# A change to a kernel

A Trainium2 kernel in Tile. Each change is traced through the code before it is run; then its result is given, and at the end why.

## The inputs

The reference program's inputs, by name, type and shape:

~~~text
x: float32 [4, 512, 256]
ctx_1024: float32 [4, 1601, 256]
L0_xattn_gamma_media: float32 [256]
L0_xattn_beta_media: float32 [256]
L0_xattn_gamma_lat: float32 [256]
L0_xattn_beta_lat: float32 [256]
L0_xattn_Wq: float32 [256, 1024]
L0_xattn_bq: float32 [1024]
L0_xattn_Wkv: float32 [256, 2048]
L0_xattn_bkv: float32 [2048]
L0_xattn_Wo: float32 [1024, 256]
L0_xattn_bo: float32 [256]
L0_ffn_w_router: float32 [256, 8]
L0_ffn_w1: float32 [8, 256, 1024]
L0_ffn_w2: float32 [8, 1024, 256]
L0_ffn_bias: float32 [1, 1, 256]
L1_xattn_Wq: float32 [256, 256]
L1_xattn_Wk: float32 [256, 256]
L1_xattn_Wv: float32 [256, 256]
L1_ffn_W1: float32 [8, 256, 1024]
L1_ffn_b1: float32 [8, 1024]
L1_ffn_W2: float32 [8, 1024, 256]
L1_ffn_b2: float32 [8, 256]
L1_ffn_Wr: float32 [256, 8]
L1_ffn_br: float32 [8]
~~~

## The kernel

This version passes the check below. Parts that the changes do not touch are left out, as marked.

~~~python
# ... lines 1 to 4 stand in the diff
from concourse._compat import with_exitstack
from concourse.masks import make_identity
F32 = mybir.dt.float32
I32 = mybir.dt.int32
AF = mybir.ActivationFunctionType
ALU = mybir.AluOpType
AX = mybir.AxisListType
PSUM = bass.MemoryType.PSUM
DRAM = bass.MemoryType.DRAM
P = 128
B, S, D = 4, 512, 256
M = 1601
NT = S // P
NX = B * NT
DC = D // P
# ... lines 20 to 22 left out
L = S + M
NJ = -(-L // P)
NM = -(-M // P)
TAIL = M - (NM - 1) * P
NB = -(-L // P)
# ... lines 28 to 30 left out
HG = P // DH1
E, FF = 8, 1024
FC = FF // P
CAP = 2 * B * S // E
SLOTS = E * CAP
CT = CAP // P
NOWHERE = 65536.0
T = B * S
G = 256
GR = G // P
# ... lines 41 to 47 stand in the diff
WIDE = WB2 + FC
def rows_of(i, n, tail):
    return tail if i == n - 1 else P
# ... lines 51 to 56 stand in the diff
    make_identity(nc, ident)
    flip = [0]
    def evacuate(dst, src):
# ... lines 60 to 64 left out
    def ln_moments(pool, src, n, tail=P, mv=None, some=None):
        if mv is None:
            mv = pool.tile([P, n, 2], F32, tag=f"mv{n}", name="mv")
            if tail < P:
                nc.vector.memset(mv, 1.0)
        for i in some or range(n):
            r = rows_of(i, n, tail)
            st = pool.tile([P, 6], F32, tag="bnst", name="st")
            nc.vector.bn_stats(st[:r], src[:r, i, :])
            nc.vector.bn_aggr(mv[:r, i, :], st[:r])
# ... lines 75 to 85 stand in the diff
        nc.vector.tensor_tensor(t, t, ve, ALU.mult)
        nc.vector.tensor_scalar(t, t, -0.5, 1.5, ALU.mult, ALU.add)
        nc.vector.tensor_tensor(rs, rs, t, ALU.mult)
        return mv, rs
    def ln_apply(dst, src, mv, rs, i, r=P):
        nc.vector.tensor_scalar(
            dst[:r, i, :], src[:r, i, :], mv[:r, i, 0:1], rs[:r, i : i + 1], ALU.subtract, ALU.mult
        )
    def layernorm(pool, dst, src, n):
        mv, rs = ln_stats(pool, src, n)
        for i in range(n):
            ln_apply(dst, src, mv, rs, i)
    def transposed(psum, tag, dst, src, n):
        for c in range(DC):
            tp = psum.tile([P, 4, P], F32, tag=tag, name="tp")
            for i in range(n):
                nc.tensor.transpose(tp[:, i, :], src[:, i, c * P : (c + 1) * P], ident)
            evacuate(dst[:, c, :], tp.rearrange("p i q -> p (i q)")[:, : n * P])
    x = [const.tile([P, NT, D], F32, name=f"x{b}") for b in range(B)]
# ... lines 105 to 107 left out
    slot_x = dram.tile([SLOTS, D], F32, name="slot_x")
    slot_y = dram.tile([SLOTS, D], F32, name="slot_y")
# ... lines 110 to 126 left out
    before = const.tile([P, P], F32, name="before")
# ... lines 128 to 139 left out
    slot = [const.tile([P, NX], I32, name=f"slot{k}") for k in range(2)]
    wr = const.tile([P, DC, E], F32, name="wr")
    bias = const.tile([P, D], F32, name="bias")
    def route(b, rt, psum, tag):
        xn = rt.tile([P, NT, D], F32, tag="xn", name="xn")
# ... lines 145 to 149 left out
        def spread(t):
            return t.unsqueeze(2).to_broadcast([P, NT, E])
# ... lines 152 to 155 left out
        def choose():
# ... lines 157 to 202 left out
            for k in range(2):
                off, at, mine = small("off"), small("at"), wide("mine")
                nc.vector.tensor_tensor(mine, hot[k], ps, ALU.mult)
                nc.vector.tensor_reduce(off, mine, AX.X, ALU.add)
                nc.vector.scalar_tensor_tensor(at, chosen[k], float(CAP), off, ALU.mult, ALU.add)
                nc.vector.tensor_scalar(off, off, float(CAP), NOWHERE, ALU.is_ge, ALU.mult)
                nc.vector.tensor_tensor(at, at, off, ALU.add)
                nc.vector.tensor_copy(slot[k][:, mine_b], at)
        def send():
            for t in range(NT):
                for k in range(2):
                    j = b * NT + t
                    nc.gpsimd.indirect_dma_start(
                        out=slot_x[:, :],
                        out_offset=bass.IndirectOffsetOnAxis(ap=slot[k][:, j : j + 1], axis=0),
                        in_=xn[:, t, :],
                        in_offset=None,
                        bounds_check=SLOTS - 1,
                        oob_is_err=False,
                    )
# ... lines 223 to 245 stand in the diff
                nc.vector.scalar_tensor_tensor(
                    xs, got[2 * t + k], prob[k][:, j : j + 1], xs, ALU.mult, ALU.add
                )
# ... lines 249 to 252 left out
    number_i = const.tile([P, NG], I32, name="number_i")
    nc.gpsimd.iota(number_i, pattern=[[1, NG]], base=0, channel_multiplier=0)
    number = const.tile([P, NG], F32, name="number")
    nc.vector.tensor_copy(number, number_i)
    full = const.tile([P, T // G], F32, name="full")
    nc.vector.tensor_scalar(full, number[:, : T // G], float(G), None, ALU.mult)
# ... lines 259 to 271 left out
    b2 = const.tile([E, D], F32, name="b2")
    def load_second():
        nc.sync.dma_start(wr2, a["Wr"].rearrange("(c p) e -> p c e", p=P))
        nc.sync.dma_start(rbias, a["br"].partition_broadcast(P))
        nc.sync.dma_start(b2, a["b2"])
    def clear_rows(empty):
        nc.gpsimd.memset(empty, 0.0)
        nc.gpsimd.memset(empty[:, :, D : D + 1], NOWHERE)
        for rows in (rows_a, rows_b):
            n = rows.shape[0]
            for i in range(0, n, 4 * P):
                some = rows[i : min(i + 4 * P, n), :]
                nc.sync.dma_start(
                    some.rearrange("(p r) d -> p r d", p=P), empty[:, : some.shape[0] // P, :]
                )
# ... lines 287 to 293 stand in the diff
                xb[:, t, :],
                mv[:, t, 0:1],
                rs[:, t : t + 1],
# ... lines 297 to 299 left out
            nc.vector.tensor_scalar(
                pay[:, t, D : D + 1], lane, float((b * NT + first + t) * P), None, ALU.add
            )
        xnT = two.tile([P, DC, n * P], F32, tag="xnT2", name="xnT2")
        yield
        transposed(psum, tag, xnT, pay, n)
        yield
        ps = psum.tile([P, n, E], F32, tag=tag, name="ps_l2")
# ... lines 308 to 316 left out
        def wide(name):
            return two.tile([P, n, E], F32, tag=name, name=name)
        def small(name):
# ... lines 320 to 326 stand in the diff
        nc.vector.tensor_tensor(lg, ps, rbias.unsqueeze(1).to_broadcast([P, n, E]), ALU.add)
        for t in range(n):
            nc.vector.max(top[:, t, :], lg[:, t, :])
# ... lines 330 to 341 stand in the diff
            cand, hk, ck = wide("cand2"), wide(f"hot2{k}"), small(f"ch2{k}")
            nc.vector.scalar_tensor_tensor(cand, rest, -64.0, iota[:, :n], ALU.mult, ALU.add)
            nc.vector.tensor_reduce(ck, cand, AX.X, ALU.min)
            nc.vector.tensor_tensor(hk, cand, spread(ck), ALU.is_equal)
            nc.vector.tensor_scalar(ck, ck, 64.0, None, ALU.add)
            nc.vector.tensor_tensor(rest, rest, hk, ALU.subtract)
            hot.append(hk)
            chosen.append(ck)
# ... lines 350 to 356 stand in the diff
            nc.vector.tensor_copy(earlier[:, t, :], taken2)
            nc.vector.tensor_tensor(taken2, taken2, cnt[:, t, :], ALU.add)
        ps = psum.tile([P, n, E], F32, tag=tag, name="ps_c2")
        flat = "p t e -> p (t e)"
        nc.tensor.matmul(
            ps.rearrange(flat), lhsT=before, rhs=cnt.rearrange(flat), start=True, stop=False
        )
# ... lines 364 to 370 stand in the diff
            off, place, at, out_of = small("off2"), wide("place"), small("at2"), small("out_of")
            nc.vector.tensor_tensor(place, hot[k], ps, ALU.mult)
            nc.vector.tensor_reduce(off, place, AX.X, ALU.add)
            if b < B - 1:
                for to, width, past in (
                    (place_a, G, ALU.is_ge),
                    (place_b, PLACES, ALU.is_lt),
                ):
                    nc.vector.tensor_scalar(out_of, off, float(G), NOWHERE, past, ALU.mult)
                    nc.vector.tensor_tensor(out_of, out_of, off, ALU.add)
                    nc.vector.scalar_tensor_tensor(
                        at, chosen[k], float(width), out_of, ALU.mult, ALU.add
                    )
                    nc.vector.tensor_copy(to[k][:, mine_b], at)
            else:
                nc.vector.scalar_tensor_tensor(
                    at, chosen[k], float(PLACES), off, ALU.mult, ALU.add
                )
# ... lines 389 to 394 stand in the diff
                    j = b * NT + first + t
                    nc.gpsimd.indirect_dma_start(
                        out=rows[:, :],
                        out_offset=bass.IndirectOffsetOnAxis(ap=at[k][:, j : j + 1], axis=0),
                        in_=pay[:, t, :],
                        in_offset=None,
# ... lines 401 to 425 stand in the diff
        rt = st.enter_context(tc.tile_pool(name="a_rt", bufs=1))
        two = st.enter_context(tc.tile_pool(name="a_two", bufs=2))
        ps_s = st.enter_context(tc.tile_pool(name="a_ps_s", bufs=1, space=PSUM))
        ps_t = st.enter_context(tc.tile_pool(name="a_ps_t", bufs=2, space=PSUM))
        ps_o = st.enter_context(tc.tile_pool(name="a_ps_o", bufs=1, space=PSUM))
# ... lines 431 to 438 left out
        ):
            for k, name in enumerate(names):
                nc.sync.dma_start(dst[:, k, :], a[name])
        nc.sync.dma_start(bo, a["bo"].partition_broadcast(P))
        kvin = one.tile([P, DC, NB, 4, 32], F32, name="kvin")
        nc.vector.memset(kvin[:, :, NB - 2 :, 3, :], 0.0)
        attns = [one.tile([P, LP], F32, name=f"attn{i}") for i in range(2)]
# ... lines 446 to 466 left out
        def keys_input(b, ctx_b):
            state = {}
# ... lines 469 to 472 left out
            def latents():
                state["lat"] = lat = one.tile([P, NT, D], F32, tag="lat", name="lat")
# ... lines 475 to 482 left out
            def group(src, n0, n, col, gb, tail, total):
                for c in range(DC):
                    tp = ps_t.tile([P, 4, P], F32, tag="t", name="tp")
# ... lines 486 to 493 left out
                    at = col
                    while at < col + width:
# ... lines 496 to 499 left out
                        if m <= 32:
                            to = kvin[:, c, c0, k, :m]
                        else:
                            to = kvin[:, c, c0 : c0 + m // 32, k, :]
                            of = of.rearrange("p (c i) -> p c i", i=32)
                        if c:
                            nc.scalar.activation(
# ... lines 507 to 510 left out
                                bias=gb[:, 1, c : c + 1],
# ... lines 512 to 645 left out
        ps = ps_t.tile([P, D], F32, tag="t", name="ps_bo")
# ... lines 647 to 663 left out
        later = [[] for _ in range(n_steps + 4)]
        tiles = {}
# ... lines 666 to 709 left out
                    tiles[n // 2, "of"] = (inv, h, b, t // 2)
# ... lines 711 to 717 left out
                    tiles["ps"] = ps_o.tile([P, 2 * P], F32, tag="o", name="ps_o")
# ... lines 719 to 722 left out
                            tiles["ps"],
                            tiles[p],
                            v_of[part],
                            tiles[p, "of"][1],
# ... lines 727 to 736 left out
                nc.scalar.copy(oT, tiles["ps"])
# ... lines 738 to 740 left out
    gat = ctx.enter_context(tc.tile_pool(name="gat", bufs=2 * NT))
# ... lines 742 to 746 left out
        w2 = wexp.tile([P, FC, D], F32, tag="w2", name="w2")
# ... lines 748 to 753 left out
    def keys_values(psum, tag, b, evacuate=evacuate):
# ... lines 755 to 785 left out
        steps = [lambda j0=j0: some_keys(0, j0) for j0 in range(0, M, 512)]
# ... lines 787 to 793 left out
    def expert(psum, pool, xT, w1, act):
        hT = pool.tile([P, FC, 512], F32, tag="hT", name="hT")
# ... lines 796 to 808 left out
        ps = psum.tile([P, D], F32, tag="y", name="ps_y")
# ... lines 810 to 818 left out
    with ExitStack() as st:
        two = st.enter_context(tc.tile_pool(name="b_two", bufs=2))
        rt = st.enter_context(tc.tile_pool(name="b_rt", bufs=1))
        ps_h = st.enter_context(tc.tile_pool(name="b_ps_h", bufs=3, space=PSUM))
        ps_y = st.enter_context(tc.tile_pool(name="b_ps_y", bufs=2, space=PSUM))
        ps_t = st.enter_context(tc.tile_pool(name="b_ps_t", bufs=2, space=PSUM))
        wexp = st.enter_context(tc.tile_pool(name="b_wexp", bufs=2))
# ... lines 826 to 831 left out
        kvs.append(run(keys_values(ps_h, "h", 1)))
        def gelu_tanh(dst, ps, f):
            nc.scalar.activation(dst, ps, AF.Gelu_apprx_tanh)
        def results(e, hT, w2):
            y = two.tile([P, CT, D], F32, tag="y", name="y")
            for t in range(CT):
                nc.vector.tensor_copy(y[:, t, :], expert_out(ps_y, hT, w2, t))
            nc.sync.dma_start(
                slot_y[e * CAP : (e + 1) * CAP, :].rearrange("(t p) d -> p t d", p=P), y
            )
        last = None
        for e in range(E):
            w1, w2 = w_next
            sx = two.tile([P, CT, D], F32, tag="sx", name="sx")
# ... lines 846 to 848 left out
            sxT = two.tile([P, DC, CAP], F32, tag="xT", name="sxT")
            transposed(ps_t, "t", sxT, sx, CT)
            hT = expert(ps_h, two, sxT, w1, gelu_tanh)
            if last:
                results(*last)
            last = (e, hT, w2)
# ... lines 855 to 861 stand in the diff
        two = st.enter_context(tc.tile_pool(name="c_two", bufs=2))
        six = st.enter_context(tc.tile_pool(name="c_six", bufs=6))
        ps_s = st.enter_context(tc.tile_pool(name="c_ps_s", bufs=3, space=PSUM))
        ps_o = st.enter_context(tc.tile_pool(name="c_ps_o", bufs=1, space=PSUM))
        ps_m = st.enter_context(tc.tile_pool(name="c_ps_m", bufs=1, space=PSUM))
        keyed = [one.tile([P, 2, M], F32, name=f"keyed{o}") for o in range(DC)]
        asked = [one.tile([P, 2, QH], F32, name=f"asked{i}") for i in range(3)]
        shift = [one.tile([P, 2, 2, P], F32, name=f"shift{i}") for i in range(2)]
        for t in shift + asked:
            nc.vector.memset(t, 0.0)
        for t in keyed:
            nc.scalar.activation(
                t, ones[:, 0:1].unsqueeze(1).to_broadcast([P, 2, M]), AF.Copy, scale=in_row[:, 0:1]
# ... lines 875 to 881 stand in the diff
            yield
            for o in range(DC):
                ps = ps_s.tile([P, 512], F32, tag="s", name="ps_q1")
# ... lines 885 to 893 left out
                yield
        units = []
        for b in range(B):
# ... lines 897 to 918 left out
        def maxima(u, g):
            b, o, f = units[u]
            t, k = divmod(g, HG)
            if g == 0:
                tops[u] = two.tile([P, 2, HG, HG], F32, tag="tops", name="tops")
            lo, hi = edges[k], edges[k + 1]
            q0 = f * QH + t * P
            pss = [ps_s.tile([P, 2, 512], F32, tag="s", name=f"ps_s{i}") for i in range(2)]
            for i in range(HG):
                rows = slice(i * DH1, (i + 1) * DH1)
                nc.tensor.matmul(
                    pss[i // 2][:, i % 2, : hi - lo],
                    lhsT=qTs[b][rows, o, q0 : q0 + P],
                    rhs=kvs[b][0][o][rows, lo:hi],
                    start=True,
                    stop=True,
                )
            for pair in range(2):
                nc.vector.tensor_reduce(
                    tops[u][:, t, 2 * pair : 2 * pair + 2, k],
                    pss[pair][:, :, : hi - lo],
                    AX.X,
                    ALU.max,
                )
# ... lines 943 to 952 left out
        def to_row(u):
            ps = ps_m.tile([P, 2, QH], F32, tag="m", name="ps_r")
            for pair in range(2):
                for t in range(2):
                    nc.tensor.transpose(
                        ps[:, pair, t * P : (t + 1) * P], shift[u % 2][:, t, pair, :], ident
                    )
            for r in (32, 96):
                nc.scalar.copy(asked[u % 3][r : r + 1], ps[r : r + 1])
# ... lines 962 to 984 left out
        def add_weights(u, j, pT):
            k = int(j in by_pool)
            if j in (0, by_pool[0]):
                return
            r = rows_of(j, NM, TAIL)
            to = sums[u, k][:r]
            (nc.gpsimd if k else nc.vector).tensor_tensor(to, to, pT[:r], ALU.add)
        def weigh(u, j, pT, ps):
            b, o, f = units[u]
            r = rows_of(j, NM, TAIL)
            for i in range(HG):
                h = o * HG + i
                pair, s = divmod(i, 2)
                nc.tensor.matmul(
# ... lines 999 to 1002 left out
                    stop=j == NM - 1,
                )
        def closing(u, ps):
            b, o, f = units[u]
            oT = two.tile([P, QH], F32, tag="oT", name="oT1")
            nc.scalar.copy(oT, ps)
            yield
            ps = ps_m.tile([P, QH], F32, tag="m", name="ps_n")
            for k in range(2):
                for i in range(HG):
                    pair, s = divmod(i, 2)
                    nc.tensor.matmul(
                        ps[i * DH1 : (i + 1) * DH1, :],
                        lhsT=ones[:, :DH1],
                        rhs=sums[u, k][:, s, pair * QH : (pair + 1) * QH],
# ... lines 1018 to 1024 stand in the diff
            ps = ps_m.tile([P, 2 * P + 2 * HG], F32, tag="m", name="tp_o")
            tp, tot = ps[:, : 2 * P], ps[:, 2 * P :]
            for t in range(2):
                nc.tensor.transpose(tp[:, t * P : (t + 1) * P], oT[:, t * P : (t + 1) * P], ident)
                nc.tensor.matmul(
                    tot[:, t * HG : (t + 1) * HG],
                    lhsT=by[:, t * P : (t + 1) * P],
                    rhs=ident[:, ::DH1],
# ... lines 1033 to 1039 stand in the diff
            nc.vector.tensor_tensor(
                got,
                tp.rearrange("p (h d) -> p h d", d=DH1),
                inv.unsqueeze(2).to_broadcast([P, 2 * HG, DH1]),
                ALU.mult,
            )
            xs = x[b][:, 2 * f : 2 * f + 2, o * P : (o + 1) * P]
            nc.vector.tensor_tensor(
                xs, xs, got.rearrange("p (t h) d -> p t (h d)", t=2), ALU.add
# ... lines 1049 to 1054 stand in the diff
            for k in range(count):
                put(step + k * every, lambda: next(gen, None))
# ... lines 1057 to 1080 stand in the diff
                    kvs.append(kv)
                    yield
                    for f in steps:
# ... lines 1084 to 1089 stand in the diff
            pass
# ... lines 1091 to 1132 stand in the diff
        two = st.enter_context(tc.tile_pool(name="d_two", bufs=2))
        three = st.enter_context(tc.tile_pool(name="d_three", bufs=3))
        four = st.enter_context(tc.tile_pool(name="d_four", bufs=4))
        five = st.enter_context(tc.tile_pool(name="d_five", bufs=5))
        ps_h = st.enter_context(tc.tile_pool(name="d_ps_h", bufs=3, space=PSUM))
        ps_y = st.enter_context(tc.tile_pool(name="d_ps_y", bufs=2, space=PSUM))
        ps_t = st.enter_context(tc.tile_pool(name="d_ps_t", bufs=2, space=PSUM))
        def told(rows, share_of):
            to = five.tile([P, GR], I32, tag="to", name="to")
            share = five.tile([P, GR], F32, tag="share", name="share")
            for r in range(GR):
# ... lines 1144 to 1157 stand in the diff
        def turned(rows, two=two):
            xT = two.tile([P, DC, G], F32, tag="xT2", name="xT2")
            tp = ps_t.tile([P, DC, GR, P], F32, tag="t", name="tp2")
            for c in range(DC):
                for r in range(GR):
                    nc.tensor.transpose(tp[:, c, r, :], rows[r][:, c * P : (c + 1) * P], ident)
            nc.vector.tensor_copy(xT, tp.rearrange("p c r q -> p c (r q)"))
            return xT
        def hidden(w, xT, two=two):
            hT = two.tile([P, FC, G], F32, tag="hT2", name="hT2")
            for f0 in range(0, FC, 2):
                ps = ps_h.tile([P, 2, G], F32, tag="h", name="ps_h2")
                for f in range(2):
                    for c in range(DC):
# ... lines 1172 to 1178 stand in the diff
                        )
                for f in range(2):
                    nc.scalar.activation(
# ... lines 1182 to 1188 stand in the diff
            ps = ps_y.tile([P, D], F32, tag="y", name="ps_y2")
            for f in range(FC):
# ... lines 1191 to 1218 stand in the diff
            ps = ps_t.tile([P, 2, E], F32, tag="t", name="ps_n")
            for k, t in enumerate((taken2, taken_a)):
                nc.tensor.matmul(ps[:, k, :], lhsT=ones, rhs=t, start=True, stop=True)
            ps_x = ps_t.tile([P, NX], F32, tag="t", name="ps_x")
            nc.tensor.matmul(ps_x, lhsT=ones, rhs=over, start=True, stop=True)
            count = one.tile([P, 2, E], F32, name="count")
            nc.vector.tensor_copy(count, ps)
            counts = one.tile([P, 2], F32, name="counts")
            nc.vector.tensor_reduce(counts[:, 1:], ps_x, AX.X, ALU.add)
            yield
            skip = one.tile([P, E], F32, name="skip")
            nc.vector.tensor_scalar(skip, count[:, 1, :], float(G), None, ALU.min)
            rest = one.tile([P, E], F32, name="rest")
            nc.vector.tensor_tensor(rest, count[:, 0, :], skip, ALU.subtract)
            steps = one.tile([P, E, T // G], F32, name="steps")
            nc.vector.tensor_tensor(
                steps, bc(rest, [P, E, T // G], 2), bc(full, [P, E, T // G], 1), ALU.is_gt
            )
            tiles = one.tile([P, E], F32, name="tiles")
            nc.vector.tensor_reduce(tiles, steps, AX.X, ALU.add)
            upto = one.tile([P, E], F32, name="upto")
            sums = one.tile([P, E, E], F32, name="sums")
# ... lines 1241 to 1257 left out
            mine = one.tile([P, NG, E], F32, name="mine2")
            nc.vector.tensor_scalar(mine, past, -1.0, 1.0, ALU.mult, ALU.add)
            nc.vector.tensor_tensor(mine[:, :, 1:], mine[:, :, 1:], past[:, :, : E - 1], ALU.mult)
            yield
            spent = one.tile([P, NG, E], F32, name="spent")
            x_at = one.tile([P, NG], F32, name="x_at")
            nc.vector.tensor_tensor(spent, past, bc(tiles, [P, NG, E], 1), ALU.mult)
            nc.vector.tensor_reduce(x_at, spent, AX.X, ALU.add)
            nc.vector.tensor_tensor(x_at, number, x_at, ALU.subtract)
            held = one.tile([P, NG], F32, name="held")
            nc.vector.tensor_scalar(held, which, float(E), float(G), ALU.is_lt, ALU.mult)
            nc.vector.tensor_tensor(x_at, x_at, held, ALU.mult)
            nc.vector.tensor_tensor(spent, mine, bc(skip, [P, NG, E], 1), ALU.mult)
            nc.vector.tensor_reduce(held, spent, AX.X, ALU.add)
            nc.vector.tensor_tensor(x_at, x_at, held, ALU.add)
            nc.vector.scalar_tensor_tensor(x_at, which, float(PLACES), x_at, ALU.mult, ALU.add)
            nc.vector.tensor_scalar(x_at, x_at, lane[:, 0:1], None, ALU.add)
            x_idx = one.tile([P, GR, NG], I32, name="x_idx")
            nc.vector.tensor_copy(x_idx[:, 0, :], x_at)
            for r in range(1, GR):
                nc.vector.tensor_scalar(x_at, x_at, float(P), None, ALU.add)
                nc.vector.tensor_copy(x_idx[:, r, :], x_at)
            state.update(mine=mine, w_idx=w_idx, x_idx=x_idx, counts=counts_i)
        state = {}
        def further_tile(i):
            rows = []
            for r in range(GR):
                got = three.tile([P, PAY], F32, tag=f"rows{r}", name=f"rows{r}")
                nc.gpsimd.indirect_dma_start(
                    out=got,
                    out_offset=None,
                    in_=rows_b[:, :],
                    in_offset=bass.IndirectOffsetOnAxis(
                        ap=state["x_idx"][:, r, i : i + 1], axis=0
                    ),
                    bounds_check=ROWS + G - 1,
# ... lines 1294 to 1302 stand in the diff
                bounds_check=E * P - 1,
                oob_is_err=False,
            )
            def share_of(to, weights):
# ... lines 1307 to 1320 stand in the diff
        next(rest)
        here = ready(*fetched.pop(0))
# ... lines 1323 to 1348 stand in the diff
                for t0 in range(0, NT, GR):
                    rows, acc = [], spare.tile([P, GR, D], F32, tag="acc", name="acc")
                    nc.vector.memset(acc, 0.0)
                    for r in range(GR):
                        j = b * NT + t0 + r
                        got = spare.tile([P, PAY], F32, tag=f"again{r}", name=f"again{r}")
                        nc.vector.memset(got, 0.0)
                        for of, at in ((rows_a, place_a), (rows_b, place_b)):
                            nc.gpsimd.indirect_dma_start(
                                out=got,
                                out_offset=None,
                                in_=of[:, :],
                                in_offset=bass.IndirectOffsetOnAxis(
                                    ap=at[0][:, j : j + 1], axis=0
                                ),
                                bounds_check=of.shape[0] - 1,
                                oob_is_err=False,
                            )
# ... lines 1367 to 1374 stand in the diff
                            nc.vector.scalar_tensor_tensor(
                                acc[:, r, :],
                                ps,
                                extra[:, b * NT + t0 + r, e : e + 1],
# ... lines 1379 to 1382 left out
                    for r in range(GR):
                        to = spare.tile([P, 1], I32, tag="to", name="to_t")
                        nc.vector.tensor_copy(to, rows[r][:, D : D + 1])
                        add_out(acc[:, r, :], to)
def _laid_out(inputs):
    import numpy as np
    def by_partition(v):
        return np.ascontiguousarray(np.asarray(v).reshape(-1, P).T)
    g = {k: np.asarray(v) for k, v in inputs.items()}
    bkv = g["L0_xattn_bkv"]
    a = {
# ... lines 1394 to 1414 left out
        "wall": np.concatenate(
# ... lines 1416 to 1420 left out
            axis=1,
# ... lines 1422 to 1443 left out
~~~

## The check

Each version is built for the chip and then run in the instruction-level simulator with its race detector on. The run must end, and the outputs must be finite and agree with the reference within bounds. A version can fail by a data race, a semaphore race, a deadlock, NaN or inf, wrong values, a read of memory that it has not written, or a refusal by the build. The simulator fills memory that was never written with NaN and refuses most reads of bytes that still belong to an earlier tile. Tile gives a tile its slot at its first write; tiles of one tag take their slots in the order in which the code first writes them, while other ready work may be reordered; a deadlock over slots is found when the kernel is built.

## Change 1, to the kernel above

~~~diff
--- before.py
+++ after.py
@@ -1,4 +1,4 @@
-from contextlib import ExitStack
+from contextlib import ExitStack, contextmanager
 import concourse.bass as bass
 import concourse.tile as tile
 from concourse import mybir
@@ -41,7 +41,7 @@
 PLACES = T + G
 ROWS = E * PLACES
 NG = (2 * T - 2 * G + E * (G - 1)) // G
-SURE = 12
+SURE = 13
 PAY = D + 1 + E
 WB1 = DC * FF
 WB2 = WB1 + FC * D
@@ -51,6 +51,27 @@
 @with_exitstack
 def xattn_ffn_twice(ctx: ExitStack, tc: tile.TileContext, a: dict, out: bass.AP):
     nc = tc.nc
+    @contextmanager
+    def in_order(*engines):
+        block = nc.cur_bb.bb
+        start = len(block.instructions)
+        yield
+        assert nc.cur_bb.bb is block
+        last = {}
+        for k, ins in enumerate(block.instructions):
+            if ins.engine not in {e.engine for e in engines}:
+                continue
+            if k >= start and ins.engine in last:
+                tc.add_manual_dep(
+                    ins,
+                    last[ins.engine].name,
+                    mybir.DependencyInfo(
+                        mybir.DependencyClass.NoSync, mybir.DependencyReason.DATA
+                    ),
+                    reason="in_order",
+                )
+            last[ins.engine] = ins
+    computing = (nc.tensor, nc.vector, nc.scalar, nc.gpsimd)
     const = ctx.enter_context(tc.tile_pool(name="const", bufs=1))
     dram = ctx.enter_context(tc.tile_pool(name="dram", bufs=1, space=DRAM))
     ident = const.tile([P, P], F32, name="ident")
@@ -75,11 +96,14 @@
         return mv
     def ln_stats(pool, src, n, tail=P):
         return ln_scale(pool, ln_moments(pool, src, n, tail), n)
-    def ln_scale(pool, mv, n):
+    def ln_root(pool, mv, n):
         ve = pool.tile([P, n], F32, tag=f"ve{n}", name="ve")
         nc.vector.tensor_scalar(ve, mv[:, :, 1], EPS, None, ALU.add)
         rs = pool.tile([P, n], F32, tag=f"rs{n}", name="rs")
         nc.scalar.activation(rs, ve, AF.Sqrt)
+        return ve, rs
+    def ln_scale(pool, mv, n, root=None):
+        ve, rs = root or ln_root(pool, mv, n)
         nc.vector.reciprocal(rs, rs)
         t = pool.tile([P, n], F32, tag=f"nt{n}", name="t")
         nc.vector.tensor_tensor(t, rs, rs, ALU.mult)
@@ -223,23 +247,22 @@
         return [normalize, choose, send]
     def collect(b):
         got = []
-        for t in range(NT):
-            for k in range(2):
-                j = b * NT + t
-                g = gat.tile([P, D], F32, tag="g", name="g")
-                nc.vector.memset(g, 0.0)
-                nc.gpsimd.indirect_dma_start(
-                    out=g,
-                    out_offset=None,
-                    in_=slot_y[:, :],
-                    in_offset=bass.IndirectOffsetOnAxis(ap=slot[k][:, j : j + 1], axis=0),
-                    bounds_check=SLOTS - 1,
-                    oob_is_err=False,
-                )
-                got.append(g)
-        return got
-    def add_collected(b, got):
-        for t in range(NT):
+        def one_of(t, k):
+            j = b * NT + t
+            g = gat.tile([P, D], F32, tag="g", name="g")
+            nc.vector.memset(g, 0.0)
+            nc.gpsimd.indirect_dma_start(
+                out=g,
+                out_offset=None,
+                in_=slot_y[:, :],
+                in_offset=bass.IndirectOffsetOnAxis(ap=slot[k][:, j : j + 1], axis=0),
+                bounds_check=SLOTS - 1,
+                oob_is_err=False,
+            )
+            got.append(g)
+        return got, [lambda t=t, k=k: one_of(t, k) for t in range(NT) for k in range(2)]
+    def add_collected(b, got, tiles=range(NT)):
+        for t in tiles:
             for k in range(2):
                 j = b * NT + t
                 xs = x[b][:, t, :]
@@ -287,7 +310,10 @@
     def route2(b, two, psum, tag, first=0, n=NT):
         xb = x[b][:, first : first + n, :]
         pay = two.tile([P, n, PAY], F32, tag="pay", name="pay")
-        mv, rs = ln_stats(two, xb, n)
+        mv = ln_moments(two, xb, n)
+        root = ln_root(two, mv, n)
+        yield
+        mv, rs = ln_scale(two, mv, n, root)
         for t in range(n):
             nc.vector.tensor_scalar(
                 pay[:, t, :D],
@@ -320,7 +346,6 @@
             return two.tile([P, n], F32, tag=name, name=name)
         def spread(t):
             return t.unsqueeze(2).to_broadcast([P, n, E])
-        yield
         lg, wb, keep, rest = wide("lg"), wide("wb"), wide("keep"), wide("rest")
         top = two.tile([P, n, 8], F32, tag="top8", name="top8")
         tot = small("totw")
@@ -330,12 +355,12 @@
         nc.vector.tensor_tensor(keep, lg, top[:, :, 1:2].to_broadcast([P, n, E]), ALU.is_ge)
         nc.vector.tensor_tensor(wb, lg, top[:, :, 0:1].to_broadcast([P, n, E]), ALU.subtract)
         nc.scalar.activation(wb, wb, AF.Exp)
+        yield
         nc.vector.tensor_tensor(wb, wb, keep, ALU.mult)
         nc.vector.tensor_reduce(tot, wb, AX.X, ALU.add)
         nc.vector.reciprocal(tot, tot)
         nc.vector.tensor_tensor(wb, wb, spread(tot), ALU.mult)
         nc.vector.tensor_copy(pay[:, :, D + 1 :], wb)
-        yield
         nc.vector.tensor_copy(rest, keep)
         hot, chosen = [], []
         for k in range(2):
@@ -350,7 +375,6 @@
         mine_b = slice(b * NT + first, b * NT + first + n)
         nc.vector.tensor_reduce(over[:, mine_b], rest, AX.X, ALU.add)
         nc.vector.tensor_tensor(extra[:, mine_b, :], rest, wb, ALU.mult)
-        yield
         cnt, earlier = wide("cnt2"), wide("earlier2")
         nc.vector.tensor_tensor(cnt, hot[0], hot[1], ALU.add)
         for t in range(n):
@@ -364,7 +388,6 @@
         nc.tensor.matmul(
             ps.rearrange(flat), lhsT=ones, rhs=earlier.rearrange(flat), start=False, stop=True
         )
-        yield
         if b == B - 2:
             nc.vector.tensor_copy(taken_a, taken2)
         for k in range(2):
@@ -389,6 +412,24 @@
                 nc.vector.tensor_copy(place_b[k][:, mine_b], at)
                 nc.vector.memset(place_a[k][:, mine_b], int(NOWHERE))
         yield
+        tp = psum.tile([P, 4, P], F32, tag=tag, name="tp_w")
+        for t in range(n):
+            nc.tensor.transpose(tp[:E, t, :], wb[:, t, :], ident)
+        wbT = two.tile([E, n * P], F32, tag="wbT", name="wbT")
+        nc.vector.tensor_copy(wbT, tp[:E, :n].rearrange("p i q -> p (i q)"))
+        for t0 in range(0, n, 2):
+            ps = psum.tile([P, 2, D], F32, tag=tag, name="ps_b2")
+            for k in range(2):
+                t = t0 + k
+                nc.tensor.matmul(
+                    ps[:, k, :], lhsT=wbT[:, t * P : (t + 1) * P], rhs=b2, start=True, stop=True
+                )
+            xs = xb[:, t0 : t0 + 2, :]
+            nc.vector.tensor_tensor(xs, xs, ps, ALU.add)
+            yield
+        nc.sync.dma_start(
+            out[b, first * P : (first + n) * P].rearrange("(t p) d -> p t d", p=P), xb
+        )
         for rows, at in ((rows_a, place_a), (rows_b, place_b))[b == B - 1 :]:
             for k in range(2):
                 for t in range(n):
@@ -401,25 +442,7 @@
                         bounds_check=E * G - 1 if rows is rows_a else ROWS - 1,
                         oob_is_err=False,
                     )
-                yield
-        yield
-        tp = psum.tile([P, 4, P], F32, tag=tag, name="tp_w")
-        for t in range(n):
-            nc.tensor.transpose(tp[:E, t, :], wb[:, t, :], ident)
-        wbT = two.tile([E, n * P], F32, tag="wbT", name="wbT")
-        nc.vector.tensor_copy(wbT, tp[:E, :n].rearrange("p i q -> p (i q)"))
-        for t0 in range(0, n, 2):
-            ps = psum.tile([P, 2, D], F32, tag=tag, name="ps_b2")
-            for k in range(2):
-                t = t0 + k
-                nc.tensor.matmul(
-                    ps[:, k, :], lhsT=wbT[:, t * P : (t + 1) * P], rhs=b2, start=True, stop=True
-                )
-            xs = xb[:, t0 : t0 + 2, :]
-            nc.vector.tensor_tensor(xs, xs, ps, ALU.add)
-        nc.sync.dma_start(
-            out[b, first * P : (first + n) * P].rearrange("(t p) d -> p t d", p=P), xb
-        )
+                    yield
     with ExitStack() as st:
         w = st.enter_context(tc.tile_pool(name="a_w", bufs=1))
         one = st.enter_context(tc.tile_pool(name="a_one", bufs=1))
@@ -855,7 +878,9 @@
             if e + 1 < E:
                 w_next = expert_weights(wexp, "w1", "w2", e + 1)
         results(*last)
-        got0 = collect(0)
+        got0, steps = collect(0)
+        for f in steps:
+            f()
     QH = 2 * P
     with ExitStack() as st:
         one = st.enter_context(tc.tile_pool(name="c_one", bufs=1))
@@ -875,7 +900,12 @@
             )
         def queries(b, qT):
             xn = one.tile([P, NT, D], F32, tag="xn", name="xn")
-            layernorm(two, xn, x[b], NT)
+            mv = ln_moments(two, x[b], NT)
+            root = ln_root(two, mv, NT)
+            yield
+            mv, rs = ln_scale(two, mv, NT, root)
+            for i in range(NT):
+                ln_apply(xn, x[b], mv, rs, i)
             yield
             xnT = one.tile([P, DC, S], F32, tag="xnT", name="xnT")
             transposed(ps_s, "s", xnT, xn, NT)
@@ -1018,7 +1048,6 @@
                         start=k == 0,
                         stop=k == 1,
                     )
-            yield
             by = one.tile([P, QH], F32, tag="by", name="by")
             nc.scalar.copy(by, ps)
             yield
@@ -1033,7 +1062,6 @@
                     start=True,
                     stop=True,
                 )
-            yield
             inv = two.tile([P, 2 * HG], F32, tag="inv", name="inv")
             nc.vector.reciprocal(inv, tot)
             got = one.tile([P, 2 * HG, DH1], F32, tag="got", name="got")
@@ -1049,6 +1077,12 @@
             )
         n_units, per_batch = len(units), 4 * NM
         at = {}
+        first_weights = []
+        def load_first_weights():
+            for i in range(0, WB1, D):
+                g = gat.tile([P, D], F32, tag="g", name="w_g")
+                nc.sync.dma_start(g, a["wall"][:P, i : i + D])
+                first_weights.append(g)
         def put(step, *fs):
             at.setdefault(step, []).extend(fs)
         def spread(step, gen, every=1, count=8):
@@ -1057,24 +1091,28 @@
         def begin(b):
             qTs[b] = two.tile([P, DC, S], F32, tag="qT", name="qT")
         for u in range(1, n_units):
-            for g in range(2 * HG):
-                put(NM * u - 5 - NM + (g * NM) // (2 * HG), lambda u=u, g=g: maxima(u, g))
             put(NM * u - 5, lambda u=u: negated(u))
-            put(NM * u - 3, lambda u=u: to_row(u))
+            put(NM * u - 4, lambda u=u: to_row(u))
             put(NM * u - 12, lambda u=u: load_queries(u))
         for b in range(B):
             s0 = per_batch * b
             if b:
                 put(s0 - 10, lambda b=b: load_keys(b, 0))
                 put(s0, lambda b=b: load_keys(b, 1))
-                spread(s0 + 12, route2(b - 1, one, ps_s, "s"), 3, 13)
+                spread(s0 + 10, route2(b - 1, one, ps_s, "s"), 2, 24)
             if b + 1 < B:
-                got = []
-                put(s0 + 1, lambda b=b, got=got: got.extend(collect(b + 1)), lambda b=b: begin(b + 1))
-                put(s0 + 16, lambda b=b, got=got: add_collected(b + 1, got))
+                put(s0 + 1, lambda b=b: begin(b + 1))
+                got, steps = collect(b + 1)
+                for k, f in enumerate(steps):
+                    put(s0 + 1 + k, f)
+                for t in range(NT):
+                    put(
+                        s0 + 14 + 2 * t,
+                        lambda b=b, got=got, t=t: add_collected(b + 1, got, (t,)),
+                    )
                 def later(b=b):
                     yield from queries(b + 1, qTs[b + 1])
-                spread(s0 + 18, later(), 2, 4)
+                spread(s0 + 22, later(), 2, 5)
             if 1 <= b and b + 1 < B:
                 def projected(b=b):
                     *kv, steps = keys_values(ps_s, "s", b + 1, nc.scalar.copy)
@@ -1084,6 +1122,7 @@
                         f()
                         yield
                 spread(s0 + 2, projected(), 2, 16)
+        put(per_batch * (B - 1) + 4, load_first_weights)
         add_collected(0, got0)
         begin(0)
         for _ in queries(0, qTs[0]):
@@ -1091,42 +1130,44 @@
         load_keys(0, 0)
         load_queries(0)
         load_keys(0, 1)
+        ordered = st.enter_context(in_order(*computing))
         for g in range(2 * HG):
             maxima(0, g)
         negated(0)
         to_row(0)
-        for step in sorted(k for k in at if k < 0):
-            for f in at.pop(step):
-                f()
+        ahead = {}
+        for u in range(1, n_units):
+            for g in range(2 * HG):
+                step = NM * u - 5 - NM + (g * NM) // (2 * HG)
+                ahead.setdefault(max(step, 0) // 2, []).append((u, g))
         held = []
-        to_add = []
-        to_close = None
-        for step in range(0, NM * n_units + 6, 2):
+        for step in range(0, NM * n_units + 10, 2):
+            first, *more = ahead.pop(step // 2, [None])
+            if first:
+                maxima(*first)
             fresh = []
             for k in range(step, step + 2):
                 u, j = divmod(k, NM)
                 if u < n_units:
                     fresh.append((u, j, weights(u, j)))
-            if to_close:
-                if next(to_close, 1):
-                    to_close = None
+            for g in more:
+                maxima(*g)
+            for h in held:
+                add_weights(*h)
             for uw, jw, pT in held:
                 if jw == 0:
                     ps_of = ps_o.tile([P, QH], F32, tag="o", name="ps_o1")
                 weigh(uw, jw, pT, ps_of)
                 if jw == NM - 1:
-                    to_close = closing(uw, ps_of)
-                    next(to_close)
-            for h in to_add:
-                add_weights(*h)
+                    ending = closing(uw, ps_of)
+                    next(ending)
+                    put(step + 4, lambda ending=ending: next(ending))
+                    put(step + 6, lambda ending=ending: next(ending, None))
             for k in range(step, step + 2):
                 for f in at.pop(k, []):
                     f()
-            held = to_add = fresh
-        if to_close:
-            for _ in to_close:
-                pass
-        assert not at, sorted(at)
+            held = fresh
+        assert not at and not ahead, (sorted(at), sorted(ahead))
     kvst.close()
     with ExitStack() as st:
         one = st.enter_context(tc.tile_pool(name="d_one", bufs=1))
@@ -1144,14 +1185,26 @@
                 nc.vector.tensor_copy(to[:, r : r + 1], rows[r][:, D : D + 1])
                 share_of(share[:, r : r + 1], rows[r][:, D + 1 :])
             return rows, to, share
+        def columns(t):
+            return lambda i, n: t[:, i : i + n]
         def first_tile(e):
             rows = []
             for r in range(GR):
                 got = three.tile([P, PAY], F32, tag=f"rows{r}", name=f"rows{r}")
                 nc.sync.dma_start(got, rows_a[e * G + r * P : e * G + (r + 1) * P, :])
                 rows.append(got)
-            w = four.tile([P, WIDE], F32, tag="w", name="w_e")
-            nc.sync.dma_start(w, a["wall"][e * P : (e + 1) * P, :])
+            if e == 0:
+                w2 = one.tile([P, WIDE - WB1], F32, name="w2_first")
+                nc.sync.dma_start(w2, a["wall"][:P, WB1:])
+                w = lambda i, n: (
+                    first_weights[i // D][:, i % D : i % D + n]
+                    if i < WB1
+                    else w2[:, i - WB1 : i - WB1 + n]
+                )
+            else:
+                t = four.tile([P, WIDE], F32, tag="w", name="w_e")
+                nc.sync.dma_start(t, a["wall"][e * P : (e + 1) * P, :])
+                w = columns(t)
             def share_of(to, weights):
                 nc.vector.tensor_copy(to, weights[:, e : e + 1])
             return w, rows, share_of
@@ -1172,7 +1225,7 @@
                         at = c * FF + (f0 + f) * P
                         nc.tensor.matmul(
                             ps[:, f, :],
-                            lhsT=w[:, at : at + P],
+                            lhsT=w(at, P),
                             rhs=xT[:, c, :],
                             start=c == 0,
                             stop=c == DC - 1,
@@ -1182,7 +1235,7 @@
                         hT[:, f0 + f, :],
                         ps[:, f, :],
                         AF.Gelu,
-                        bias=w[:, WB2 + f0 + f : WB2 + f0 + f + 1],
+                        bias=w(WB2 + f0 + f, 1),
                     )
             return hT
         def second(w, hT, r):
@@ -1191,28 +1244,28 @@
                 nc.tensor.matmul(
                     ps,
                     lhsT=hT[:, f, r * P : (r + 1) * P],
-                    rhs=w[:, WB1 + f * D : WB1 + (f + 1) * D],
+                    rhs=w(WB1 + f * D, D),
                     start=f == 0,
                     stop=f == FC - 1,
                 )
             return ps
         flat_out = out.rearrange("b s d -> (b s) d")
-        def add_out(y, to):
+        def add_out(y, to, n=T):
             nc.gpsimd.indirect_dma_start(
-                out=flat_out,
+                out=flat_out[:n, :],
                 out_offset=bass.IndirectOffsetOnAxis(ap=to, axis=0),
                 in_=y,
                 in_offset=None,
-                bounds_check=T - 1,
+                bounds_check=n - 1,
                 oob_is_err=False,
                 compute_op=ALU.add,
             )
-        def results(w, to, share, hT):
+        def results(w, to, share, hT, n=T):
             for r in range(GR):
                 ps = second(w, hT, r)
                 y = five.tile([P, D], F32, tag=f"y{r}", name=f"y{r}")
                 nc.vector.tensor_scalar(y, ps, share[:, r : r + 1], None, ALU.mult)
-                add_out(y, to[:, r : r + 1])
+                add_out(y, to[:, r : r + 1], n)
         def bc(t, shape, at):
             return t.unsqueeze(at).to_broadcast(shape)
         def table():
@@ -1294,9 +1347,9 @@
                     oob_is_err=False,
                 )
                 rows.append(got)
-            w = four.tile([P, WIDE], F32, tag="w", name="w_e")
+            t = four.tile([P, WIDE], F32, tag="w", name="w_e")
             nc.gpsimd.indirect_dma_start(
-                out=w,
+                out=t,
                 out_offset=None,
                 in_=a["wall"],
                 in_offset=bass.IndirectOffsetOnAxis(ap=state["w_idx"][:, i : i + 1], axis=0),
@@ -1307,14 +1360,14 @@
                 of = two.tile([P, E], F32, tag="told", name="told")
                 nc.vector.tensor_tensor(of, weights, state["mine"][:, i, :], ALU.mult)
                 nc.vector.tensor_reduce(to, of, AX.X, ALU.add)
-            return w, rows, share_of
+            return columns(t), rows, share_of
         def routing():
             yield from route2(B - 1, two, ps_t, "t")
             yield from table()
         rest = routing()
         fetched = [first_tile(0), first_tile(1)]
         more = [lambda e=e: first_tile(e) for e in range(2, E)]
-        more += [lambda i=i: further_tile(i) for i in range(SURE)]
+        more += [lambda i=i: further_tile(i) for i in range(SURE + 1)]
         def ready(w, rows, share_of):
             return (w, turned(rows), *told(rows, share_of)[1:])
         last = None
@@ -1323,26 +1376,29 @@
         for i in range(E + SURE):
             w, xT, to, share = here
             hT = hidden(w, xT)
-            for _ in range(3):
+            for _ in range(2):
                 next(rest, None)
             if more:
                 fetched.append(more.pop(0)())
-            if fetched:
+            if i + 1 < E + SURE:
                 here = ready(*fetched.pop(0))
+            next(rest, None)
             if last:
                 results(*last)
-            last = (w, to, share, hT)
+            next(rest, None)
+            last = (w, to, share, hT, T - S if i < E else T)
         results(*last)
         assert next(rest, None) is None
-        n_tiles = tc.nc.values_load(state["counts"][0:1, 0:1], min_val=0, max_val=NG)
-        ties = tc.nc.values_load(state["counts"][0:1, 1:2], min_val=0, max_val=E * T)
-        def beyond(i):
+        n_tiles = nc.values_load(state["counts"][0:1, 0:1], min_val=0, max_val=NG)
+        ties = nc.values_load(state["counts"][0:1, 1:2], min_val=0, max_val=E * T)
+        def beyond(i, fetched):
             with tc.If(n_tiles > i):
-                w, xT, to, share = ready(*further_tile(i))
+                ahead = further_tile(i + 1) if i + 1 < NG else None
+                w, xT, to, share = ready(*fetched)
                 results(w, to, share, hidden(w, xT))
-                if i + 1 < NG:
-                    beyond(i + 1)
-        beyond(SURE)
+                if ahead:
+                    beyond(i + 1, ahead)
+        beyond(SURE, fetched.pop())
         spare = st.enter_context(tc.tile_pool(name="d_spare", bufs=1))
         with tc.If(ties > 0):
             for b in range(B):
@@ -1367,8 +1423,9 @@
                         rows.append(got)
                     xT = turned(rows, spare)
                     for e in range(E):
-                        w = spare.tile([P, WIDE], F32, tag="w", name="w_t")
-                        nc.sync.dma_start(w, a["wall"][e * P : (e + 1) * P, :])
+                        t = spare.tile([P, WIDE], F32, tag="w", name="w_t")
+                        nc.sync.dma_start(t, a["wall"][e * P : (e + 1) * P, :])
+                        w = columns(t)
                         hT = hidden(w, xT, spare)
                         for r in range(GR):
                             ps = second(w, hT, r)
~~~

### Trace

1. Hunks in order.
- `SURE` 12 to 13; `in_order` adds NoSync edges per computing engine.
- `ln_scale` splits off `ln_root` (tags `ve{n}`, `rs{n}`).
- `collect` returns 8 steps on tag `g` (`bufs=8`); `add_collected` takes tiles.
- `route2`: yields move, the `b2` add and `out` store precede the scatters, one yield per scatter.
- `queries` gains a yield; `closing` loses two (`ps_m`, `bufs=1`).
- `load_first_weights` fills tag `g`.
- Attention schedule: new steps, `ahead`, loop bound +10.
- `w` becomes a function; `w2_first` is new; `add_out` takes `n`.
- Expert loop: four `next` calls per trip, one more fetch; `beyond` prefetches across `tc.If`.

2. Constants: `NM` = 13, `per_batch` = 52, 16 units, `WB1` = 2048, `WIDE` = 4104, `NG` = 5624 // 256 = 21.

3. `in_order`: do the edges form a cycle alone? Each edge joins `ins` to `last[ins.engine]`, the previous instruction in code order. It is entered last on `st`, so it exits before the pools. A cycle needs a slot whose earlier tile is read or written later in the code; steps 4 to 7 test that.

4. Tag `g`. `got0` holds 8 slots and `add_collected(0, got0)` reads them before the loop. Batch 1 is gathered at steps 1 to 8 and added at 14, 16, 18, 20. Batch 2: 53 to 60, added by 72. Batch 3: 105 to 112, added by 124. `load_first_weights` at 160 takes 2048 / 256 = 8 slots, all free, and no printed line allocates `g` afterwards. `queries(b + 1)` starts at s0+22, after the last add at s0+20. One added yield is matched by the count 4 to 5, ending at s0+30; the first `maxima` of the batch is at 52 − 18 = s0+34.

5. `ahead`. For u = 1 the steps are −5, −4, −2, −1, 1, 3, 4, 6, so buckets 0, 0, 0, 0, 0, 1, 2, 3; `negated(1)` at 8 and `to_row(1)` at 9 follow. For u = 15 the last group is step 188, `negated` 190. `tops` has two slots and at most two tiles live. `projected` ends at s0+32, before s0+34.

6. `closing`. The first `next` copies `ps_o1` to `oT` before the next unit's `jw == 0` tile takes the one slot. At step+4 `ps_n` is written and read by `nc.scalar.copy(by, ps)` in one segment; at step+6 `tp_o` is written and read in one segment. `to_row` also opens and closes its `m` tile at once, so the single slot is never held over a yield. `add_weights` for j = 12 now runs before the closing. Unit 15: k = 207, held at 208, segments at 212 and 214, inside the bound 218. The pool of `sums` is in lines left out.

7. `route2(b - 1)` starts at s0+10. Is `x[b - 1]` final? The last unit's j = 12 is k = s0−1, held at s0, finished at s0+6. Yes. Printed yields: 5 + 2 + 16 = 23, with 24 calls, the last at s0+56 (212 for b = 3); the next batch's `pay` is written from s0+64. `ps_l2` and `ps_c2` are now read without a printed yield between. `pay` is written from `xb` before `xs` gets `ps_b2`, so the scattered rows keep their values.

8. `w` for e = 0. `w(at, P)` with at = 1024 + 7·128 = 1920 gives `first_weights[7][:, 128:256]`, columns 1920 to 2047. `w(WB1 + 7 * D, D)` gives `w2[:, 1792:2048]`; the bias at 4096 + 7 gives column 2055 of 2056. All are loaded under those names. `w2_first` adds 8224 bytes; the total cannot be formed from the printed lines.

9. `add_out` with n = `T - S` = 1536 for i < 8. `rows_a` is scattered only for b < 3 (`[b == B - 1 :]`), so its token numbers are below 1536 or `NOWHERE`. The range is disjoint from the store of `out[3]`, which is traced long before trip 8.

10. Expert loop counts. `more` has 6 + 14 = 20 entries, popped at i = 0 to 19; 22 fetches against 1 + 20 `ready` calls leave `further_tile(13)` for `beyond`. `further_tile(0)` at i = 6 follows 1 + 24 + 2 = 27 calls; printed yields are 15 in `route2` and 2 in `table`, so `state` is set unless lines 1241 to 1257 add many. Tag `w` at trip i holds tiles i−1, i, i+1, i+2: four of four, tight but sufficient. The lines forming `w_idx` for a tile past `n_tiles` are left out.

11. `beyond`. Before the change each tile was fetched and read inside one `If` body, ahead of the nested `If`. Now tile 13 is written outside and read inside `If(n_tiles > 13)`; `ahead = further_tile(i + 1)` is written in block i and read only in the nested block i+1. Can a slot come back in time? A tile's release depends on all its readers, and an `If` is scheduled as one unit that does not interleave with the code around it. Seen from the level that allocated tile i+1, its reader is the whole nested block, which contains all deeper blocks.
- Entering block 13: `rows0` holds tile 13, 1 of 3.
- Block 13 fetches tile 14: 2 of 3.
- Block 14 fetches tile 15: 3 of 3.
- Block 15 fetches tile 16: no slot, as tiles 13, 14 and 15 are freed only when blocks 13, 14 and 15 end, and these wait on this fetch.
Tag `w` (`bufs=4`) runs out one level later, at tile 17; the nest goes on to tile 20. All levels are scheduled at build time, whatever `n_tiles` is at run time. If a release can be placed inside the inner block, two tiles are live per level and the nest fits.

12. Weighing. Steps 3 to 10 close on printed lines, apart from what the left-out lines hide, such as the `sums` pool, the SBUF total and `w_idx`; a fault in `w_idx` would show only at run time. Step 11 gives a slot cycle on `rows0` and `rows1` that does not depend on data and would be met at the build, before any run-time fault. The forecast is a deadlock over slots found at the build, with a pass the next most likely result if tiles are freed inside the nested blocks.

Verdict before the run: it deadlocks (chance of passing: 36 in 100).

### Result

The version deadlocked.

~~~text
DeadlockException: Deadlock detected!
Tile rows0_17035 (needed by I-17034, BassTileConditionalBlock from kernel.py::1395) is waiting for a slot of tag 'rows0' (without tag= or offset=, a tile's tag is its name) of pool 'd_three' (bufs=3); only 2 of that tag's slots are held (by rows0_16777, rows0_16948), but this control-flow block can't start until as many are free as its body uses.
If the tiles on a line above must be live at the same time, raise bufs= for their tag or give some of them another tag.
  line 1497, in kernel: with tile.TileContext(nc) as tc:
~~~

## Trying a fix

Step 11 found this. `rows0_16777` and `rows0_16948` fit tiles 13 and 14, and `rows0_17035` tile 15; the stop is one level earlier, since the block needs its slots free before starting. No deeper block may hold an outer block's tile.

~~~diff
--- before.py
+++ after.py
@@ -1392,12 +1392,12 @@
         n_tiles = nc.values_load(state["counts"][0:1, 0:1], min_val=0, max_val=NG)
         ties = nc.values_load(state["counts"][0:1, 1:2], min_val=0, max_val=E * T)
-        def beyond(i, fetched):
+        def beyond(i, fetched=None):
             with tc.If(n_tiles > i):
-                ahead = further_tile(i + 1) if i + 1 < NG else None
-                w, xT, to, share = ready(*fetched)
+                w, xT, to, share = ready(*(fetched or further_tile(i)))
                 results(w, to, share, hidden(w, xT))
-                if ahead:
-                    beyond(i + 1, ahead)
+                if fetched is None and i + 1 < NG:
+                    beyond(i + 1)
         beyond(SURE, fetched.pop())
+        beyond(SURE + 1)
         spare = st.enter_context(tc.tile_pool(name="d_spare", bufs=1))
         with tc.If(ties > 0):
~~~

Tile 13 stays fetched ahead, but its block now has no nested block and ends before `beyond(SURE + 1)`. Tiles 14 to 20 are each fetched and read in one body, the form that passed before the change, so `rows0`, `rows1` and `w` no longer accumulate. One more outer `If` adds little risk. A race or a bad `w_idx` for tile 13, which the build error hid, is the main remaining danger; a pass is more likely. Chance of passing: 73 in 100.

The patched version passed the check.

The pass confirms that tile 13 can be prefetched across one boundary while tiles 14 to 20 are each fetched and read in one body. It does not show whether any deeper prefetch would fit, and the patched version was not run on a chip. The patch cures the fault for the check. It gives up the prefetch of tiles 14 to 20 and puts the block for tile 14 after the block for tile 13 instead of inside it; there are eight blocks, 13 to 20, with or without the patch. The value of `n_tiles` is not printed, so the pass does not show that the bodies of these blocks ran; the build, however, had to order all of them. "No deeper block may hold an outer block's tile" is too wide: block 13 still reads a tile written outside it.

## Why change 1 failed

The deciding rule comes from the message: a block "can't start until as many are free as its body uses". A tile's release depends on all its readers, and an `If` is scheduled as one unit, so a tile written at one level and read in a nested block keeps its slot until that whole block ends. The body of block 14 fetches only tile 15 outside its nested block, so a refusal with one slot free means that nested blocks enter the count. How they are counted is not printed: by the tile numbers above, block 13 had been let in with two slots free.

The waiting block, likely `n_tiles > 14`, has one free slot and needs more than one; the message does not print the number. In the earlier kernel `ready(*further_tile(i))` fetched and read each tile ahead of the nested `If`, so none crossed a boundary.

On a chip. The build stops while the instructions are being ordered, so no program exists and nothing reaches a chip.

The trace in hindsight. Step 11 decided it, with the right cause, tag and pool, but it placed the stall one level too deep, because it let each block start and looked for a slot only at the fetch, and so missed the check at the block's entry. "Block 14 fetches tile 15: 3 of 3" and "Block 15 fetches tile 16: no slot" do not happen: the message shows 2 slots held and a block refused at entry, likely block 14.

The result settles the open doubt: by the numbers above, tile 13, which block 13 reads ahead of its nested block, still holds its slot when block 14 is refused, so it is not freed inside block 13. That `w` runs out "at tile 17" was not reached. Steps 6 and 10 rested on left-out lines (`sums`, `w_idx`); the patched version keeps that code and still prefetches tile 13, and it passes in the simulator.

To carry over. When a prefetch writes a tile in one `tc.If` level and reads it in a nested one, count that slot as held until the nested block ends. At each block's entry, allow for a check of the tag's free slots in which the tiles of nested blocks count too, not only what it holds at once.
